# A change to a kernel

A Trainium2 kernel in Tile. Each change is traced through the code before it is run; then its result is given, and at the end why.

## The inputs

From the reference program:

~~~python
kernel_name = 'mk_conv_seq_d4_conv_nhwc128_d1afa3'
~~~

The reference program's inputs, by name, type and shape:

~~~text
x: float32 [4, 64, 64, 128]
L0_conv_qkv_w: float32 [128, 384]
L0_conv_qkv_b: float32 [384]
L0_conv_proj_w: float32 [128, 128]
L0_conv_proj_b: float32 [128]
L0_conv_rpb: float32 [4, 13, 13]
L0_conv_g1_w: float32 [128, 64]
L0_conv_g1_b: float32 [64]
L0_conv_g2_w: float32 [64, 1]
L0_conv_g2_b: float32 [1]
L1_conv_gn_scale: float32 [128]
L1_conv_gn_bias: float32 [128]
L1_conv_wq: float32 [128, 128]
L1_conv_bq: float32 [128]
L1_conv_wk: float32 [128, 128]
L1_conv_bk: float32 [128]
L1_conv_wv: float32 [128, 128]
L1_conv_bv: float32 [128]
L1_conv_wo: float32 [128, 128]
L1_conv_bo: float32 [128]
L2_conv_W_left: float32 [128, 128]
L2_conv_b_left: float32 [128]
L2_conv_W_right: float32 [128, 128]
L2_conv_b_right: float32 [128]
L2_conv_W_gate: float32 [128, 128]
L2_conv_b_gate: float32 [128]
L2_conv_W_eq: float32 [128, 128]
L2_conv_b_eq: float32 [128]
L2_conv_W_out: float32 [128, 128]
L2_conv_b_out: float32 [128]
L2_conv_ln_scale: float32 [128]
L2_conv_ln_bias: float32 [128]
L3_conv_Win: float32 [128, 512]
L3_conv_conv_w: float32 [256, 1, 3, 3]
L3_conv_conv_b: float32 [256]
L3_conv_Wxproj: float32 [256, 10]
L3_conv_dt_weight: float32 [4, 256, 8]
L3_conv_A_log: float32 [1024, 1]
L3_conv_D_param: float32 [1024]
L3_conv_dt_bias: float32 [1024]
L3_conv_gamma: float32 [256]
L3_conv_beta: float32 [256]
L3_conv_Wout: float32 [256, 128]
~~~

## The kernel

This version passes the check below. Parts that the changes do not touch are left out, as marked.

~~~python
from contextlib import ExitStack
import concourse.bass as bass
import concourse.tile as tile
from concourse import mybir
from concourse.masks import make_identity
from concourse._compat import with_exitstack
F32 = mybir.dt.float32
AF = mybir.ActivationFunctionType
ALU = mybir.AluOpType
AX = mybir.AxisListType
PSUM = bass.MemoryType.PSUM
DRAM = bass.MemoryType.DRAM
P = 128
B, H, W, C = 4, 64, 64, 128
L = H * W
NT = L // P
CH = 512
NCH = L // CH
HEADS, HD, KS = 4, 32, 7
NEG = -1.0e30
GH = 64
DI = 256
RANK = 8
NDBL = RANK + 2
MA = {}
MB = {}
COL = {}
ROW = {}
def _layout(into, parts):
    at = 0
    for name, n in parts:
        into[name] = (at, at + n)
        at += n
    return at
NMA = _layout(MA, [("qkv", 384), ("proj", 128), ("g1", GH), ("wq", 128), ("wk", 128), ("wv", 128), ("wo", 128),
                   ("left", 128), ("right", 128), ("gate", 128), ("eq", 128), ("out", 128), ("group", 128), ("cmask", 64)])
NMB = _layout(MB, [("win", 512), ("wout", 256), ("wx", 2 * NDBL)])
NCOL = _layout(COL, [("bq0", 1), ("bk0", 1), ("g1b", 1), ("g2w", 1), ("gn_s", 1), ("gn_b", 1), ("bq", 1), ("bk", 1),
                     ("b_left", 1), ("b_right", 1), ("b_gate", 1), ("b_eq", 1), ("ln_s", 1), ("ln_b", 1),
                     ("conv_b", 2), ("a_log", 8), ("d", 8), ("dt_b", 8), ("gamma", 2), ("beta", 2)])
NROW = _layout(ROW, [("bv0", 128), ("proj_b", 128), ("bv", 128), ("bo", 128), ("b_out", 128), ("g2b", 1)])
@with_exitstack
def conv_seq(ctx, tc, x, mata, matb, cols, rows, rpb, dtw, convw, sel, out):
# ... lines 44 to 46 left out
    dram = ctx.enter_context(tc.tile_pool(name="dram", bufs=1, space=DRAM))
    const = ctx.enter_context(tc.tile_pool(name="const", bufs=1))
    x3_d = [dram.tile([P, L], F32, name=f"x3_d{b}") for b in range(B)]
    ident = const.tile([P, P], F32, name="ident")
    make_identity(nc, ident)
    col = const.tile([P, NCOL], F32, name="col")
    nc.sync.dma_start(col, cols)
    def cl(name, i=0, n=1, p=P):
        a = COL[name][0] + i
        return col[0:p, a:a + n]
# ... lines 57 to 59 left out
def layers_0_to_2(ctx, tc, xf, mata, rows, rpb, ident, cl, dram, x3_d):
    nc = tc.nc
    wp = ctx.enter_context(tc.tile_pool(name="wa", bufs=1))
    big = ctx.enter_context(tc.tile_pool(name="big", bufs=1))
    tmp = ctx.enter_context(tc.tile_pool(name="tmp", bufs=2))
    sml = ctx.enter_context(tc.tile_pool(name="sml", bufs=3))
    psp = ctx.enter_context(tc.tile_pool(name="psA", bufs=1, space=PSUM))
    def ps_s(shape, name):
        return psp.tile(shape, F32, name=name, tag="s", bufs=4)
    def ps_t(shape, name):
        return psp.tile(shape, F32, name=name, tag="t", bufs=2)
    def ps_o(shape, name):
        return psp.tile(shape, F32, name=name, tag="o", bufs=2)
    ma = wp.tile([P, NMA], F32, name="ma")
    nc.sync.dma_start(ma, mata)
    row = wp.tile([P, NROW], F32, name="row")
    nc.scalar.dma_start(row, rows.partition_broadcast(P))
    def m(name, p=P):
        return ma[0:p, MA[name][0]:MA[name][1]]
    def rw(name, tiles=None):
        r = row[:, ROW[name][0]:ROW[name][1]]
        return r if tiles is None else r.unsqueeze(1).to_broadcast([P, tiles, r.shape[-1]])
    def ring(shape, name):
        return big.tile(shape, F32, name=name, tag="ring", bufs=5)
    def load_x(b):
        xt = ring([P, NT, C], f"x_{b}")
        src = xf[b].rearrange("(j p) c -> p j c", p=P)
        for g in range(4):
            nc.sync.dma_start(xt[:, 8 * g:8 * g + 8, :], src[:, 8 * g:8 * g + 8, :])
        return xt
    x_next = load_x(0)
    BR, BW = 2 * KS + 1, W + 12
    bt_d = dram.tile([HEADS, BR, W, BW], F32, name="bt_d")
    flat = bt_d.rearrange("h r q k -> (h r q k)")
    n_all = HEADS * BR * W * BW
    zero = tmp.tile([P, n_all // P // 24], F32, name="zero", tag="zero", bufs=1)
# ... lines 96 to 104 left out
    NJ = 2 * KS
    bias_e = wp.tile([P, HEADS, NJ, W], F32, name="bias_e")
    bias_g = wp.tile([P, HEADS, 8, W], F32, name="bias_g")
# ... lines 108 to 119 left out
    w_le = wp.tile([P, P], F32, name="w_le")
    nc.vector.tensor_tensor(w_le, m("left"), m("eq"), ALU.add)
    b_le = wp.tile([P, 1], F32, name="b_le")
    nc.vector.tensor_tensor(b_le, cl("b_left"), cl("b_eq"), ALU.add)
    b_rs = wp.tile([P, 1], F32, name="b_rs")
    nc.vector.tensor_scalar(b_rs, cl("b_right"), float(W), None, ALU.mult)
    ones = wp.tile([P, P], F32, name="ones")
    nc.vector.memset(ones, 1.0)
    wv_t = wp.tile([P, P], F32, name="wv_t")
    wvo = wp.tile([P, P], F32, name="wvo")
    vrow = wp.tile([P, C], F32, name="vrow")
    bqk = wp.tile([P, 2], F32, name="bqk")
    spread = wp.tile([P, 2, P], F32, name="spread")
# ... lines 133 to 150 left out
    def transpose_tiles(src, j0, dst, evac):
        pt = ps_t([P, 4, P], "pt")
        for k in range(4):
            nc.tensor.transpose(pt[:, k, :], src[:, j0 + k, :], ident)
        evac(dst, pt.rearrange("p k t -> p (k t)"))
    def window(i):
        if 2 <= i < NT - 2:
            return (2 * i - 3) * W, 512, lambda h: bias_g[:, h], [(0, i - 2 + k) for k in range(4)]
        if i < 2:
            j0, first, blocks = 6 - 2 * i, 0, [(1, k) for k in range(4)]
        else:
            first = H - KS
            j0, blocks = first - 2 * i + 6, [(0, NT - 4 + k) for k in range(4)]
        return first * W, KS * W, lambda h: bias_e[:, h, j0:j0 + KS, :], blocks
    def layer_0(b, xt):
        xT = ring([P, L], f"xT_{b}")
        qT = big.tile([P, L], F32, name=f"qT0_{b}", tag="qT")
        kT = big.tile([P, L], F32, name=f"kT0_{b}", tag="kT")
        v = big.tile([P, NT + 4, C], F32, name=f"v0_{b}", tag="v")
        graw = sml.tile([P, NT], F32, name="graw", tag="graw", bufs=1)
        gate = sml.tile([P, NT], F32, name="gate", tag="gate", bufs=1)
        q0, k0 = MA["qkv"][0], MA["qkv"][0] + C
        for n in range(NCH):
# ... lines 174 to 183 left out
            g1 = tmp.tile([GH, CH], F32, name="g1", tag="g1")
# ... lines 185 to 202 left out
        def bias_in(i):
            gb = tmp.tile([P, C], F32, name="gb", tag="gb")
            nc.gpsimd.tensor_scalar(gb, rw("proj_b"), gate[:, i:i + 1], 1.0, ALU.mult, ALU.mult)
            nc.gpsimd.tensor_tensor(xt[:, i, :], xt[:, i, :], gb, ALU.add)
        def pin(ins):
            return tc.keep_in_program_order(ins)
        pairs, tiles = {}, {}
        class Tile0:
            pass
        def score(i):
# ... lines 213 to 217 left out
            t.mx = sml.tile([P, HEADS], F32, name="mx0", tag="mx0", bufs=4)
            t.sm = sml.tile([P, HEADS], F32, name="sm0", tag="sm0", bufs=4)
# ... lines 220 to 232 left out
        def soften(i):
            t = tiles[i]
            for h in range(HEADS):
                pin(nc.scalar.activation(
                    t.pr[:, h], t.pr[:, h], AF.Exp, bias=t.mx[:, h:h + 1], accum_out=t.sm[:, h:h + 1]
                ))
        def normalise(i):
            t = tiles[i]
            pin(nc.vector.reciprocal(t.sm, t.sm))
            for h in range(HEADS):
                nc.gpsimd.tensor_scalar(t.pr[:, h], t.pr[:, h], t.sm[:, h:h + 1], 1.0, ALU.mult, ALU.mult)
        def by_key(i, heads, ev):
            t = tiles[i]
            if heads[0] == 0:
                t.prT = []
            for h in heads:
                pt = ps_t([P, 4, P], "pt0")
                for k in range(4):
                    n = min(P, t.nk - k * P)
                    pin(nc.tensor.transpose(pt[0:n, k, :], t.pr[:, h, k * P:k * P + n], ident))
                prT = tmp.tile([P, 4, P], F32, name="prT0", tag="c512", bufs=9)
                if t.nk == 512:
                    pin(ev(prT, pt))
                else:
                    pin(ev(prT[:, 0:3, :], pt[:, 0:3, :]))
                    pin(ev(prT[0:64, 3, :], pt[0:64, 3, :]))
                t.prT.append(prT)
        def value(i):
            t = tiles[i]
            po = ps_o([P, P], "po0")
            for k, (even, vt) in enumerate(t.blocks):
                n = min(P, t.nk - k * P)
                for h in range(HEADS):
                    hp = slice(HD * h, HD * h + HD)
                    pin(nc.tensor.matmul(
                        po[hp, :], lhsT=v[0:n, NT * even + vt, hp], rhs=t.prT[h][0:n, k, :],
                        start=(k == 0), stop=(k == 3),
                    ))
            t.oT = tmp.tile([P, P], F32, name="oT0", tag="oT")
            return pin(nc.scalar.copy(t.oT, po))
        def project(i):
            t = tiles.pop(i)
            pp = ps_o([P, C], "pp0")
            pin(nc.tensor.matmul(pp, lhsT=t.oT, rhs=m("proj"), start=True, stop=True))
            pin(nc.vector.scalar_tensor_tensor(xt[:, i, :], pp, gate[:, i:i + 1], xt[:, i, :], ALU.mult, ALU.add))
        for i in range(-3, NT + 2):
            if i + 3 < NT:
# ... lines 280 to 284 left out
            if 0 <= i < NT:
                by_key(i, (0, 1), nc.scalar.copy)
            if 0 <= i + 2 < NT:
                soften(i + 2)
# ... lines 289 to 292 left out
    def layer_1(b, xt):
        hT = ring([P, L], f"hT_{b}")
        st = sml.tile([P, NCH, 6], F32, name="st1", tag="st1", bufs=1)
        for n in range(NCH):
            cs = bass.ts(n, CH)
            transpose_tiles(xt, 4 * n, hT[:, cs], nc.scalar.copy)
            nc.vector.bn_stats(st[:, n, :], hT[:, cs])
        mv = sml.tile([P, 2], F32, name="mv1", tag="mv1", bufs=1)
        nc.vector.bn_aggr(mv, st)
        pm = ps_o([P, 1], "pm")
        nc.tensor.matmul(pm, lhsT=m("group"), rhs=mv[:, 0:1], start=True, stop=True)
        gm = sml.tile([P, 1], F32, name="gm", tag="gm", bufs=1)
        nc.vector.tensor_copy(gm, pm)
        dv = sml.tile([P, 1], F32, name="dv", tag="dv", bufs=1)
        nc.vector.tensor_tensor(dv, mv[:, 0:1], gm, ALU.subtract)
        vv = sml.tile([P, 1], F32, name="vv", tag="vv", bufs=1)
        nc.vector.scalar_tensor_tensor(vv, dv, dv, mv[:, 1:2], ALU.mult, ALU.add)
        pvar = ps_o([P, 1], "pvar")
        nc.tensor.matmul(pvar, lhsT=m("group"), rhs=vv, start=True, stop=True)
        sd = sml.tile([P, 1], F32, name="sd", tag="sd", bufs=1)
        nc.vector.tensor_scalar(sd, pvar, 1e-6, None, ALU.add)
        nc.scalar.activation(sd, sd, AF.Sqrt)
        ga = sml.tile([P, 1], F32, name="ga", tag="ga", bufs=1)
        nc.vector.reciprocal(ga, sd)
        nc.vector.tensor_tensor(ga, ga, cl("gn_s"), ALU.mult)
        qT = big.tile([P, L], F32, name=f"qT1_{b}", tag="qT")
        kT = big.tile([P, L], F32, name=f"kT1_{b}", tag="kT")
        v = big.tile([P, NT, C + 1], F32, name=f"v1_{b}", tag="v")
        nc.gpsimd.memset(v[:, :, C:C + 1], 1.0)
        for n in range(NCH):
            cs = bass.ts(n, CH)
            nc.vector.tensor_scalar(hT[:, cs], hT[:, cs], gm, ga, ALU.subtract, ALU.mult)
            pq = ps_s([P, CH], "pq1")
            nc.tensor.matmul(pq, lhsT=m("wq"), rhs=hT[:, cs], start=True, stop=True)
            nc.scalar.activation(qT[:, cs], pq, AF.Identity, bias=bqk[:, 0:1], scale=C ** -0.5)
            pk = ps_s([P, CH], "pk1")
            nc.tensor.matmul(pk, lhsT=m("wk"), rhs=hT[:, cs], start=True, stop=True)
            nc.scalar.activation(kT[:, cs], pk, AF.Identity, bias=bqk[:, 1:2])
            pv = ps_s([P, 4, C], "pv1")
            for k in range(4):
                nc.tensor.matmul(pv[:, k, :], lhsT=hT[:, bass.ts(4 * n + k, P)], rhs=wvo, start=True, stop=True)
            nc.vector.tensor_tensor(
                v[:, 4 * n:4 * n + 4, 0:C], pv, vrow.unsqueeze(1).to_broadcast([P, 4, C]), ALU.add
            )
        G = 4
        class Block:
            pass
        def start(i):
            k = Block()
            k.st = ring([P, NT, P], "st")
            k.mx = tmp.tile([P, 2 * G, P], F32, name="mx1", tag="mx1")
            return k
        def score(i, k, g):
            ps = ps_s([P, G, P], "sc1")
            for r in range(G):
                nc.tensor.matmul(
                    ps[:, r, :], lhsT=kT[:, bass.ts(G * g + r, P)], rhs=qT[:, bass.ts(i, P)], start=True, stop=True
                )
            nc.scalar.copy(k.st[:, G * g:G * g + G, :], ps)
            if g == 3:
                nc.vector.tensor_tensor(k.mx, k.st[:, 0:8, :], k.st[:, 8:16, :], ALU.max)
            elif g in (5, 7):
                nc.vector.tensor_tensor(k.mx, k.mx, k.st[:, 4 * g - 4:4 * g + 4, :], ALU.max)
        def soften(k):
# ... lines 357 to 359 left out
            pt = ps_t([P, P], "pt1")
            nc.tensor.transpose(pt, mx[:, 0, :], ident)
            nm = sml.tile([P, 1], F32, name="nm1", tag="nm1")
            nc.vector.tensor_reduce(nm, pt, AX.X, ALU.max, negate=True)
            dm = tmp.tile([P, P], F32, name="dm1", tag="dm1")
            nc.vector.tensor_scalar(dm, ident, nm, None, ALU.mult)
            pb = ps_t([P, P], "pb1")
            nc.tensor.matmul(pb, lhsT=ones, rhs=dm, start=True, stop=True)
            for h in range(2):
                part = k.st[:, 16 * h:16 * h + 16, :]
                nc.vector.tensor_tensor(part, part, pb.unsqueeze(1).to_broadcast([P, 16, P]), ALU.add)
                nc.scalar.activation(part, part, AF.Exp)
        def value(k, g):
            if g == 0:
                k.po = ps_o([P, C + 1], "po1")
            for j in range(G * g, G * g + G):
                nc.tensor.matmul(k.po, lhsT=k.st[:, j, :], rhs=v[:, j, :], start=(j == 0), stop=(j == NT - 1))
        def finish(i, k):
            ri = sml.tile([P, 1], F32, name="ri1", tag="ri1")
            nc.vector.reciprocal(ri, k.po[:, C:C + 1])
            nc.vector.scalar_tensor_tensor(xt[:, i, :], k.po[:, 0:C], ri, xt[:, i, :], ALU.mult, ALU.add)
        blocks = {}
        for i in range(NT + 2):
# ... lines 383 to 393 left out
    def layer_2(b, xt):
        mv = sml.tile([P, NT, 2], F32, name="mv2", tag="mv2", bufs=1)
        for n in range(NCH):
            xT = tmp.tile([P, CH], F32, name="x2T", tag="c512", bufs=9)
            transpose_tiles(xt, 4 * n, xT, nc.scalar.copy)
            rs = sml.tile([P, CH // W], F32, name="rs", tag="rs")
            nc.vector.tensor_reduce(rs, xT.rearrange("p (r w) -> p r w", w=W), AX.X, ALU.add)
            pr = ps_o([P, CH // W], "pr2")
            nc.tensor.matmul(pr, lhsT=m("right"), rhs=rs, start=True, stop=True)
            rt = sml.tile([P, CH // W], F32, name="rt", tag="rt")
            nc.vector.tensor_scalar(rt, pr, b_rs, None, ALU.add)
            pg = ps_s([P, CH], "pg2")
            nc.tensor.matmul(pg, lhsT=m("gate"), rhs=xT, start=True, stop=True)
            sg = tmp.tile([P, CH], F32, name="sg", tag="c512", bufs=9)
            nc.scalar.activation(sg, pg, AF.Sigmoid, bias=cl("b_gate"))
            pl = ps_s([P, CH], "pl2")
            nc.tensor.matmul(pl, lhsT=w_le, rhs=xT, start=True, stop=True)
            o1 = tmp.tile([P, CH], F32, name="o1", tag="c512", bufs=9)
            nc.vector.scalar_tensor_tensor(
                o1.rearrange("p (r w) -> p r w", w=W), pl.rearrange("p (r w) -> p r w", w=W), b_le,
                rt.unsqueeze(2).to_broadcast([P, CH // W, W]), ALU.add, ALU.mult,
            )
            nc.gpsimd.tensor_tensor(o1, o1, sg, ALU.mult)
            py = ps_s([P, 4, C], "py2")
            for k in range(4):
                nc.tensor.matmul(py[:, k, :], lhsT=o1[:, bass.ts(k, P)], rhs=m("out"), start=True, stop=True)
            xs = xt[:, 4 * n:4 * n + 4, :]
            nc.gpsimd.tensor_tensor(xs, xs, rw("b_out", 4), ALU.add)
            nc.vector.tensor_tensor(xs, py, xs, ALU.add)
            for k in range(4):
                st = sml.tile([P, 6], F32, name="st2", tag="st2")
                nc.vector.bn_stats(st, xt[:, 4 * n + k, :])
                nc.vector.bn_aggr(mv[:, 4 * n + k, :], st)
        rd = sml.tile([P, NT], F32, name="rd2", tag="rd2", bufs=1)
        nc.vector.tensor_scalar(rd, mv[:, :, 1], 1e-5, None, ALU.add)
        nc.scalar.activation(rd, rd, AF.Sqrt)
        nc.vector.reciprocal(rd, rd)
        for n in range(NCH):
            for j in range(4 * n, 4 * n + 4):
                nc.vector.tensor_scalar(
                    xt[:, j, :], xt[:, j, :], mv[:, j, 0:1], rd[:, j:j + 1], ALU.subtract, ALU.mult
                )
            x3 = tmp.tile([P, CH], F32, name="x3", tag="c512", bufs=9)
            transpose_tiles(
                xt, 4 * n, x3,
                lambda o, i: nc.vector.tensor_scalar(o, i, cl("ln_s"), cl("ln_b"), ALU.mult, ALU.add),
            )
            nc.sync.dma_start(x3_d[b][:, bass.ts(n, CH)], x3)
    for b in range(B):
        xt = x_next
# ... lines 444 to 448 left out
@with_exitstack
def layer_3(ctx, tc, of, matb, dtw, convw, sel, ident, cl, dram, x3_d):
    nc = tc.nc
    wp = ctx.enter_context(tc.tile_pool(name="wb", bufs=1))
    def stored(name):
        return [[dram.tile([P, L], F32, name=f"{name}{b}_{f}") for f in range(2)] for b in range(B)]
    ub_d, zf_d, y_d = stored("ub_d"), stored("zf_d"), [stored("yn_d"), stored("yt_d")]
    z_d = [dram.tile([P, L], F32, name=f"z_d{f}") for f in range(2)]
    bc_d = [[dram.tile([1, L], F32, name=f"bc_d{b}_{r}") for r in range(3)] for b in range(B)]
    mb = wp.tile([P, NMB], F32, name="mb")
    nc.sync.dma_start(mb, matb)
    win, wout, wx = (MB[k][0] for k in ("win", "wout", "wx"))
    dbl = wp.tile([P, L], F32, name="dbl")
    dt = wp.tile([P, DI], F32, name="dt")
    nc.sync.dma_start(dt, dtw)
    na = wp.tile([P, 2 * B], F32, name="na")
    nc.scalar.activation(na, cl("a_log", n=2 * B), AF.Exp)
    nc.vector.tensor_scalar(na, na, -1.0, None, ALU.mult)
    gw = wp.tile([P, 2, C], F32, name="gw")
    bw = wp.tile([P, C], F32, name="bw")
    eps = wp.tile([P, 1], F32, name="eps")
    nc.vector.memset(eps, 1e-5)
    def turned(t):
        return t.rearrange("p (i j) -> p j i", j=W)
    def at(t, order, lo, hi):
        t = t[:, ::-1] if order & 1 else t
        t = turned(t) if order & 2 else t.rearrange("p (i j) -> p i j", j=W)
        return t[:, lo // W:hi // W, :]
    def by_rows(t):
        return t.rearrange("p (i j) -> p i j", j=W)
    RC = CH // W
    taps_pe = [(0, 0), (0, -1), (0, 1)]
    taps_ve = [(-1, 0), (-1, -1), (-1, 1), (1, 0), (1, -1), (1, 1)]
    with tc.tile_pool(name="a", bufs=2) as ap, tc.tile_pool(name="psB", bufs=2, space=PSUM) as psp:
        for f in range(2):
            nc.vector.tensor_scalar(
                gw[:, f, :], mb[:, wout + C * f:wout + C * f + C], cl("gamma", f), None, ALU.mult
            )
        pb = psp.tile([P, C], F32, name="pb", tag="d")
        for f in range(2):
            bb = ap.tile([P, P], F32, name="bb", tag="bb", bufs=1)
            nc.vector.tensor_copy(bb, cl("beta", f).to_broadcast([P, P]))
            nc.tensor.matmul(pb, lhsT=bb, rhs=mb[:, wout + C * f:wout + C * f + C], start=(f == 0), stop=(f == 1))
        nc.vector.tensor_copy(bw, pb)
        share = ap.tile([P, P], F32, name="share", tag="bb", bufs=1)
        nc.vector.memset(share, 1.0 / DI)
        pg = psp.tile([P, C], F32, name="pg3", tag="d")
# ... lines 496 to 499 left out
        cw = ap.tile([P, 3, DI], F32, name="cw", tag="cw", bufs=1)
        nc.sync.dma_start(cw, convw[3:6].partition_broadcast(P))
        nc.vector.tensor_tensor(cw, cw, mb[:, win:win + DI].unsqueeze(1).to_broadcast([P, 3, DI]), ALU.mult)
        cc = ap.tile([P, 2, 9], F32, name="cc", tag="cc", bufs=1)
        for f in range(2):
            nc.scalar.dma_start(cc[:, f, :], convw[:, P * f:P * f + P].rearrange("t p -> p t"))
        zs = [ap.tile([P, L], F32, name=f"zs{f}", tag=f"zs{f}", bufs=1) for f in range(2)]
        xbs, us, bbs = {}, {}, {}
        def region(n, dy, dx):
            return max(0, -dy - RC * n), min(RC, H - dy - RC * n), max(0, -dx), min(W, W - dx)
        def project(b, n):
            if n == 0:
                xbs[b] = [ap.tile([P, H, W], F32, name=f"xb{f}", tag=f"xb{f}") for f in range(2)]
            x = ap.tile([P, RC, W], F32, name="x3T", tag="x3T", bufs=6)
            nc.sync.dma_start(x, by_rows(x3_d[b][:, bass.ts(n, CH)]))
            for f in range(2):
                pi = psp.tile([P, RC, W], F32, name="pi", tag="i")
                nc.tensor.matmul(pi, lhsT=mb[:, win + P * f:win + P * f + P], rhs=x, start=True, stop=True)
                nc.scalar.copy(xbs[b][f][:, RC * n:RC * n + RC, :], pi)
                pz = psp.tile([P, RC, W], F32, name="pz", tag="i")
                nc.tensor.matmul(pz, lhsT=mb[:, win + DI + P * f:win + DI + P * f + P], rhs=x, start=True, stop=True)
                zf = ap.tile([P, CH], F32, name="zf", tag="zf", bufs=3)
                nc.scalar.activation(by_rows(zf), pz, AF.Silu)
                nc.sync.dma_start(zf_d[b][f][:, bass.ts(n, CH)], zf)
            return x
        def convolve(b, n, x):
            pd = psp.tile([P, CH], F32, name="pd", tag="d")
            rows = slice(32 * b, 32 * b + NDBL)
            for f in range(2):
                xb = xbs[b][f]
                pc = psp.tile([P, RC, W], F32, name="pc", tag="c", bufs=4)
                for t, (dy, dx) in enumerate(taps_pe):
                    r0, r1, c0, c1 = region(n, dy, dx)
                    nc.tensor.matmul(
                        pc[:, r0:r1, c0:c1], lhsT=cw[:, 1 + dx, P * f:P * f + P],
                        rhs=x[:, r0:r1, c0 + dx:c1 + dx], start=(t == 0), stop=(t == 2),
                    )
                for dy, dx in taps_ve:
                    r0, r1, c0, c1 = region(n, dy, dx)
                    tap = 3 * (dy + 1) + dx + 1
                    nc.vector.scalar_tensor_tensor(
                        pc[:, r0:r1, c0:c1], xb[:, RC * n + r0 + dy:RC * n + r1 + dy, c0 + dx:c1 + dx],
                        cc[:, f, tap:tap + 1], pc[:, r0:r1, c0:c1], ALU.mult, ALU.add,
                    )
                u = us[b, n, f] = ap.tile([P, CH], F32, name="u", tag="u", bufs=20)
                nc.scalar.activation(u, pc.rearrange("p r w -> p (r w)"), AF.Silu, bias=cl("conv_b", f))
                d = cl("d", 2 * b + f)
                zv = at(zs[f], b, CH * n, CH * n + CH)
                if b == 0:
                    nc.scalar.activation(zv, by_rows(u), AF.Copy, scale=d)
                else:
                    du = ap.tile([P, CH], F32, name="du", tag="du")
                    nc.scalar.activation(du, u, AF.Copy, scale=d)
                    nc.gpsimd.tensor_tensor(zv, zv, by_rows(du), ALU.add)
                nc.tensor.matmul(
                    pd[rows, :], lhsT=mb[:, wx + NDBL * f:wx + NDBL * f + NDBL], rhs=u,
                    start=(f == 0), stop=(f == 1),
                )
            nc.vector.tensor_copy(dbl[rows, bass.ts(n, CH)], pd[rows, :])
            if n == NCH - 1:
                for r in range(2):
                    row = 32 * b + RANK + r
                    nc.sync.dma_start(bc_d[b][r], dbl[row:row + 1, :])
                nc.sync.dma_start(by_rows(bc_d[b][2])[0], turned(bc_d[b][1])[0])
                bbs[b] = ap.tile([P, L], F32, name="bb3", tag="bb3", bufs=1)
                nc.sync.dma_start(bbs[b], bc_d[b][0][0].partition_broadcast(P))
        def times_b(b, n, engine):
            cs = bass.ts(n, CH)
            for f in range(2):
                u = us.pop((b, n, f))
                engine.tensor_tensor(u, u, bbs[b][:, cs], ALU.mult)
                nc.sync.dma_start(ub_d[b][f][:, cs], u)
        chunks = [(b, n) for b in range(B) for n in range(NCH)]
        xs = {0: project(0, 0)}
        for j, (b, n) in enumerate(chunks):
            if j + 1 < len(chunks):
                xs[j + 1] = project(*chunks[j + 1])
            convolve(b, n, xs.pop(j))
            if b > 0:
                times_b(b - 1, n, nc.gpsimd)
        for n in range(NCH):
            times_b(B - 1, n, nc.vector if n & 1 else nc.gpsimd)
        for f in range(2):
            nc.sync.dma_start(z_d[f], zs[f])
    SC = 2 * CH
    NSC = L // SC
    with tc.tile_pool(name="y", bufs=1) as yp, tc.tile_pool(name="s", bufs=2) as sp, tc.tile_pool(
            name="psC", bufs=2, space=PSUM) as psp:
        def load_ub(f, k):
            ub = yp.tile([P, L], F32, name="ub", tag="ub", bufs=2)
            for g in range(2):
                half = bass.ts(g, L // 2)
                nc.sync.dma_start(ub[:, half], ub_d[k][f][:, half])
            return ub
        def load_c(k, t):
            cb = yp.tile([P, L], F32, name="cb", tag="cb", bufs=2)
            nc.sync.dma_start(cb, bc_d[k][1 + t][0].partition_broadcast(P))
            return cb
        def pairs():
            fks = [(f, k) for f in range(2) for k in range(B)]
            ub, cb = load_ub(0, 0), load_c(0, 0)
            for j, (f, k) in enumerate(fks):
                after = fks[j + 1] if j + 1 < len(fks) else None
                cs = [cb, load_c(k, 1)]
                ub_after = load_ub(*after) if after else None
                for p in range(2):
                    if p and after:
                        cb = load_c(after[1], 0)
                    for n in (reversed(range(NSC)) if k & 1 else range(NSC)):
                        yield [(f, k, 2 * p + j, n, ub, cs[p]) for j in range(2)]
                ub = ub_after
        def act(ins):
            return tc.keep_in_program_order(ins)
        def deltas(pair):
            pdt = psp.tile([P, 2, 2, CH], F32, name="pdt", tag="dt", bufs=1)
            for g in range(2):
                for j, (f, k, b, n, _, _) in enumerate(pair):
                    o, g0 = 32 * b, SC * n + CH * g
                    nc.tensor.matmul(
                        pdt[:, j, g, :], lhsT=dt[o:o + RANK, P * f:P * f + P],
                        rhs=at(dbl[o:o + RANK, :], k & 2, g0, g0 + CH), start=True, stop=True,
                    )
            parts = []
            for j, (f, k, b, n, ub, _) in enumerate(pair):
                kf = 2 * k + f
                de = sp.tile([P, SC], F32, name="de", tag="de", bufs=5)
                act(nc.scalar.activation(de, pdt[:, j].rearrange("p g t -> p (g t)"), AF.Softplus, bias=cl("dt_b", kf)))
                inp = sp.tile([P, SC], F32, name="inp", tag="inp", bufs=3)
                nc.gpsimd.tensor_tensor(
                    by_rows(inp), by_rows(de), at(ub, b ^ (k & 1), SC * n, SC * n + SC), ALU.mult
                )
                parts.append((de, inp))
            return parts
        def decay(step, de):
            f, k = step[0:2]
            h = psp.tile([P, SC], F32, name="h", tag="h")
            act(nc.scalar.activation(h, de, AF.Exp, scale=na[:, 2 * k + f:2 * k + f + 1]))
            return h
        ys, ends = {}, {}
        def back(f, k, b, n, ub, cb, inp, h):
            order = b ^ (k & 1)
            lo, hi = SC * n, SC * (n + 1)
            first, last = (NSC - 1, 0) if k & 1 else (0, NSC - 1)
            way = slice(None, None, -1) if k & 1 else slice(None)
            prev = 0.0 if n == first else ends[b]
            nc.vector.tensor_tensor_scan(h[:, way], h[:, way], inp[:, way], prev, ALU.mult, ALU.add)
            if n != last:
                ends[b] = sp.tile([P, 1], F32, name="end", tag="end", bufs=4)
                nc.vector.tensor_copy(ends[b], h[:, 0:1] if k & 1 else h[:, SC - 1:SC])
            c = (cb[:, ::-1] if order & 1 else cb)[:, lo:hi]
            if not k & 1 and n == first:
                ys[b] = yp.tile([P, L], F32, name="y", tag="y", bufs=4)
            y = ys[b][:, lo:hi]
            if k & 1:
                yo = sp.tile([P, SC], F32, name="yo", tag="yo")
                nc.vector.tensor_tensor(yo, h, c, ALU.mult)
                nc.gpsimd.tensor_tensor(y, y, yo, ALU.add)
                if n == last:
                    nc.sync.dma_start(y_d[k >> 1][b][f], ys[b])
            elif (b ^ k) & 2:
                nc.vector.tensor_tensor(y, h, c, ALU.mult)
            else:
                zi = sp.tile([P, SC], F32, name="zi", tag="zi")
                nc.sync.dma_start(zi, z_d[f][:, bass.ts(NSC - 1 - n if b & 1 else n, SC)])
                nc.vector.tensor_tensor(h, h, c, ALU.mult)
                nc.vector.tensor_tensor(y, h, zi[:, ::-1] if b & 1 else zi, ALU.add)
        todo = pairs()
        pair = next(todo)
        parts = deltas(pair)
        while pair:
            after = next(todo, None)
            coming = deltas(after) if after else None
            hs = [decay(step, de) for step, (de, _) in zip(pair, parts)]
            for step, (_, inp), h in zip(pair, parts, hs):
                back(*step, inp, h)
            pair, parts = after, coming
    with tc.tile_pool(name="o", bufs=2) as op, tc.tile_pool(name="psD", bufs=2, space=PSUM) as psp:
        for b in range(B):
            yt = op.tile([P, 2, L], F32, name="yt", tag="yt")
            for f in range(2):
                nc.sync.dma_start(yt[:, f, :], y_d[1][b][f])
            for n in range(NCH):
                cs = bass.ts(n, CH)
                yc = op.tile([P, 2, CH], F32, name="yc", tag="yc", bufs=4)
                zc = op.tile([P, 2, CH], F32, name="zc", tag="zc", bufs=4)
                for f in range(2):
                    nc.sync.dma_start(yc[:, f, :], y_d[0][b][f][:, cs])
                    nc.scalar.dma_start(zc[:, f, :], zf_d[b][f][:, cs])
                    yr = by_rows(yc[:, f, :])
                    nc.gpsimd.tensor_tensor(yr, yr, at(yt[:, f, :], 2, CH * n, CH * n + CH), ALU.add)
                nc.vector.tensor_tensor(yc, yc, zc, ALU.mult)
                py = psp.tile([P, 4, DI], F32, name="py", tag="y")
                mv = op.tile([P, 4, 2], F32, name="mv3", tag="mv3", bufs=3)
                po = psp.tile([P, 4, C], F32, name="po3", tag="o")
                for k in range(4):
                    ts = bass.ts(k, P)
                    for f in range(2):
                        nc.tensor.transpose(py[:, k, P * f:P * f + P], yc[:, f, ts], ident)
                    st = op.tile([P, 6], F32, name="st3", tag="st3", bufs=3)
                    nc.vector.bn_stats(st, py[:, k, :])
                    nc.vector.bn_aggr(mv[:, k, :], st)
                    for f in range(2):
                        nc.tensor.matmul(po[:, k, :], lhsT=yc[:, f, ts], rhs=gw[:, f, :], start=(f == 0), stop=(f == 1))
                rd = op.tile([P, 4], F32, name="rd3", tag="rd3", bufs=3)
                nc.scalar.activation(rd, mv[:, :, 1], AF.Sqrt, bias=eps)
                nc.vector.reciprocal(rd, rd)
                ot = op.tile([P, 4, C], F32, name="ot", tag="ot", bufs=3)
                for k in range(4):
                    nc.scalar.activation(ot[:, k, :], po[:, k, :], AF.Copy, scale=rd[:, k:k + 1])
                nc.gpsimd.tensor_tensor(ot, ot, bw.unsqueeze(1).to_broadcast([P, 4, C]), ALU.add)
                nc.sync.dma_start(of[b, CH * n:CH * n + CH, :].rearrange("(k p) c -> p k c", p=P), ot)
def packed(v):
    import numpy as np
    def put(n, parts, where):
        a = np.zeros((P, n), np.float32)
        for name, value in parts.items():
            value = value.reshape(value.shape[0], -1)
            a[0:value.shape[0], where[name][0]:where[name][1]] = value
        return a
    def halves(a):
        return a.reshape(-1, P).T
    group = np.kron(np.eye(32), np.full((4, 4), 0.25)).astype(np.float32)
    qc, kc = np.arange(W)[:, None], np.arange(W)[None, :]
    start = np.clip(qc - KS // 2, 0, W - KS)
    cmask = np.where((kc >= start) & (kc < start + KS), 0.0, NEG).astype(np.float32)
# ... lines 725 to 733 left out
    matb = put(NMB, {
        "win": L3("Win"),
        "wout": L3("Wout").reshape(2, P, C).transpose(1, 0, 2),
        "wx": L3("Wxproj").reshape(2, P, NDBL).transpose(1, 0, 2),
    }, MB)
    cols = put(NCOL, {
        "bq0": halves(L0("qkv_b"))[:, 0:1], "bk0": halves(L0("qkv_b"))[:, 1:2],
        "g1b": L0("g1_b")[:, None], "g2w": L0("g2_w"),
        "gn_s": halves(L1("gn_scale")), "gn_b": halves(L1("gn_bias")), "bq": halves(L1("bq")), "bk": halves(L1("bk")),
        "b_left": halves(L2("b_left")), "b_right": halves(L2("b_right")), "b_gate": halves(L2("b_gate")),
# ... lines 744 to 748 left out
    dtw[:, 0:RANK] = L3("dt_weight").transpose(0, 2, 1)
    rows = np.zeros((NROW,), np.float32)
    for name, value in {
        "bv0": L0("qkv_b")[2 * C:], "proj_b": L0("proj_b"), "bv": L1("bv"), "bo": L1("bo"),
        "b_out": L2("b_out"), "g2b": L0("g2_b"),
    }.items():
        rows[ROW[name][0]:ROW[name][1]] = value
    arrays = {
        "x": v["x"], "mata": mata, "matb": matb, "cols": cols, "rows": rows,
        "rpb": L0("rpb"), "dtw": dtw.reshape(P, DI),
        "convw": L3("conv_w").reshape(DI, 9).T, "sel": sel.reshape(P, 2, P),
    }
    return {k: np.ascontiguousarray(a) for k, a in arrays.items()}
def kernel(**inputs):
    import numpy as np
    import concourse.bacc as bacc
    from concourse.bass_utils import run_bass_kernel_spmd
    arrays = packed({k: np.asarray(a) for k, a in inputs.items()})
    nc = bacc.Bacc("TRN2", target_bir_lowering=False, num_devices=1)
    args = {
        k: nc.dram_tensor(f"in_{k}", a.shape, mybir.dt.from_np(a.dtype), kind="ExternalInput").ap()
        for k, a in arrays.items()
    }
    out = nc.dram_tensor("out", (B, H, W, C), F32, kind="ExternalOutput").ap()
    with tile.TileContext(nc) as tc:
        conv_seq(tc, **args, out=out)
    r = run_bass_kernel_spmd(nc, [{f"in_{k}": a for k, a in arrays.items()}], core_ids=[0])
    return r.results[0]["out"]
~~~

## The check

Each version is built for the chip and then run in the instruction-level simulator with its race detector on. The run must end, and the outputs must be finite and agree with the reference within bounds. A version can fail by a data race, a semaphore race, a deadlock, NaN or inf, wrong values, a read of memory that it has not written, or a refusal by the build. The simulator fills memory that was never written with NaN and refuses most reads of bytes that still belong to an earlier tile. Tile gives a tile its slot at its first write; tiles of one tag take their slots in the order in which the code first writes them, while other ready work may be reordered; a deadlock over slots is found when the kernel is built.

## Change 1, to the kernel above

~~~diff
--- before.py
+++ after.py
@@ -449,7 +449,9 @@
 @with_exitstack
 def layer_3(ctx, tc, of, matb, dtw, convw, sel, ident, cl, dram, x3_d):
     nc = tc.nc
-    wp = ctx.enter_context(tc.tile_pool(name="wb", bufs=1))
+    def pool(name, bufs=1, **kw):
+        return tc.tile_pool(name=name, bufs=bufs, reuse_waits="tile", **kw)
+    wp = ctx.enter_context(pool("wb"))
     def stored(name):
         return [[dram.tile([P, L], F32, name=f"{name}{b}_{f}") for f in range(2)] for b in range(B)]
     ub_d, zf_d, y_d = stored("ub_d"), stored("zf_d"), [stored("yn_d"), stored("yt_d")]
@@ -468,6 +470,13 @@
     bw = wp.tile([P, C], F32, name="bw")
     eps = wp.tile([P, 1], F32, name="eps")
     nc.vector.memset(eps, 1e-5)
+    ub_s, cb_s = [wp.tile([P, L], F32, name="ub_0")], [wp.tile([P, L], F32, name="cb_0")]
+    def load_ub(tile, f, k):
+        for g in range(2):
+            half = bass.ts(g, L // 2)
+            nc.sync.dma_start(tile[:, half], ub_d[k][f][:, half])
+    def load_c(tile, k, t):
+        nc.sync.dma_start(tile, bc_d[k][1 + t][0].partition_broadcast(P))
     def turned(t):
         return t.rearrange("p (i j) -> p j i", j=W)
     def at(t, order, lo, hi):
@@ -479,7 +488,8 @@
     RC = CH // W
     taps_pe = [(0, 0), (0, -1), (0, 1)]
     taps_ve = [(-1, 0), (-1, -1), (-1, 1), (1, 0), (1, -1), (1, 1)]
-    with tc.tile_pool(name="a", bufs=2) as ap, tc.tile_pool(name="psB", bufs=2, space=PSUM) as psp:
+    with pool("a", 2) as ap, pool("psB", 2, space=PSUM) as psp:
+        zs = [ap.tile([P, L], F32, name=f"zs{f}", tag=f"zs{f}", bufs=1) for f in range(2)]
         for f in range(2):
             nc.vector.tensor_scalar(
                 gw[:, f, :], mb[:, wout + C * f:wout + C * f + C], cl("gamma", f), None, ALU.mult
@@ -503,30 +513,26 @@
         cc = ap.tile([P, 2, 9], F32, name="cc", tag="cc", bufs=1)
         for f in range(2):
             nc.scalar.dma_start(cc[:, f, :], convw[:, P * f:P * f + P].rearrange("t p -> p t"))
-        zs = [ap.tile([P, L], F32, name=f"zs{f}", tag=f"zs{f}", bufs=1) for f in range(2)]
-        xbs, us, bbs = {}, {}, {}
+        xbs = [ap.tile([P, H, W], F32, name=f"xb{f}", tag=f"xb{f}", bufs=1) for f in range(2)]
+        us, bbs = {}, {}
         def region(n, dy, dx):
             return max(0, -dy - RC * n), min(RC, H - dy - RC * n), max(0, -dx), min(W, W - dx)
         def project(b, n):
-            if n == 0:
-                xbs[b] = [ap.tile([P, H, W], F32, name=f"xb{f}", tag=f"xb{f}") for f in range(2)]
             x = ap.tile([P, RC, W], F32, name="x3T", tag="x3T", bufs=6)
             nc.sync.dma_start(x, by_rows(x3_d[b][:, bass.ts(n, CH)]))
             for f in range(2):
                 pi = psp.tile([P, RC, W], F32, name="pi", tag="i")
                 nc.tensor.matmul(pi, lhsT=mb[:, win + P * f:win + P * f + P], rhs=x, start=True, stop=True)
-                nc.scalar.copy(xbs[b][f][:, RC * n:RC * n + RC, :], pi)
+                nc.scalar.copy(xbs[f][:, RC * n:RC * n + RC, :], pi)
                 pz = psp.tile([P, RC, W], F32, name="pz", tag="i")
                 nc.tensor.matmul(pz, lhsT=mb[:, win + DI + P * f:win + DI + P * f + P], rhs=x, start=True, stop=True)
-                zf = ap.tile([P, CH], F32, name="zf", tag="zf", bufs=3)
+                zf = ap.tile([P, CH], F32, name="zf", tag="zf", bufs=4)
                 nc.scalar.activation(by_rows(zf), pz, AF.Silu)
-                nc.sync.dma_start(zf_d[b][f][:, bass.ts(n, CH)], zf)
+                nc.scalar.dma_start(zf_d[b][f][:, bass.ts(n, CH)], zf)
             return x
         def convolve(b, n, x):
-            pd = psp.tile([P, CH], F32, name="pd", tag="d")
-            rows = slice(32 * b, 32 * b + NDBL)
             for f in range(2):
-                xb = xbs[b][f]
+                xb = xbs[f]
                 pc = psp.tile([P, RC, W], F32, name="pc", tag="c", bufs=4)
                 for t, (dy, dx) in enumerate(taps_pe):
                     r0, r1, c0, c1 = region(n, dy, dx)
@@ -551,11 +557,18 @@
                     du = ap.tile([P, CH], F32, name="du", tag="du")
                     nc.scalar.activation(du, u, AF.Copy, scale=d)
                     nc.gpsimd.tensor_tensor(zv, zv, by_rows(du), ALU.add)
-                nc.tensor.matmul(
-                    pd[rows, :], lhsT=mb[:, wx + NDBL * f:wx + NDBL * f + NDBL], rhs=u,
-                    start=(f == 0), stop=(f == 1),
-                )
-            nc.vector.tensor_copy(dbl[rows, bass.ts(n, CH)], pd[rows, :])
+            if n % 4 == 3:
+                pd = psp.tile([P, CH], F32, name="pd", tag="d")
+                for f in range(2):
+                    for g in range(4):
+                        nc.tensor.matmul(
+                            pd[32 * g:32 * g + NDBL, :], lhsT=mb[:, wx + NDBL * f:wx + NDBL * f + NDBL],
+                            rhs=us[b, n - 3 + g, f], start=(f == 0), stop=(f == 1),
+                        )
+                for g in range(4):
+                    nc.scalar.copy(
+                        dbl[32 * b:32 * b + NDBL, bass.ts(n - 3 + g, CH)], pd[32 * g:32 * g + NDBL, :]
+                    )
             if n == NCH - 1:
                 for r in range(2):
                     row = 32 * b + RANK + r
@@ -563,6 +576,9 @@
                 nc.sync.dma_start(by_rows(bc_d[b][2])[0], turned(bc_d[b][1])[0])
                 bbs[b] = ap.tile([P, L], F32, name="bb3", tag="bb3", bufs=1)
                 nc.sync.dma_start(bbs[b], bc_d[b][0][0].partition_broadcast(P))
+                if b == 1:
+                    load_ub(ub_s[0], 0, 0)
+                    load_c(cb_s[0], 0, 0)
         def times_b(b, n, engine):
             cs = bass.ts(n, CH)
             for f in range(2):
@@ -583,31 +599,23 @@
             nc.sync.dma_start(z_d[f], zs[f])
     SC = 2 * CH
     NSC = L // SC
-    with tc.tile_pool(name="y", bufs=1) as yp, tc.tile_pool(name="s", bufs=2) as sp, tc.tile_pool(
-            name="psC", bufs=2, space=PSUM) as psp:
-        def load_ub(f, k):
-            ub = yp.tile([P, L], F32, name="ub", tag="ub", bufs=2)
-            for g in range(2):
-                half = bass.ts(g, L // 2)
-                nc.sync.dma_start(ub[:, half], ub_d[k][f][:, half])
-            return ub
-        def load_c(k, t):
-            cb = yp.tile([P, L], F32, name="cb", tag="cb", bufs=2)
-            nc.sync.dma_start(cb, bc_d[k][1 + t][0].partition_broadcast(P))
-            return cb
+    yp = ctx.enter_context(pool("y"))
+    ub_s.append(yp.tile([P, L], F32, name="ub_1"))
+    cb_s.append(yp.tile([P, L], F32, name="cb_1"))
+    ys = [yp.tile([P, L], F32, name=f"y{b}") for b in reversed(range(B))][::-1]
+    with pool("s", 2) as sp, pool("psC", 2, space=PSUM) as psp:
         def pairs():
             fks = [(f, k) for f in range(2) for k in range(B)]
-            ub, cb = load_ub(0, 0), load_c(0, 0)
             for j, (f, k) in enumerate(fks):
                 after = fks[j + 1] if j + 1 < len(fks) else None
-                cs = [cb, load_c(k, 1)]
-                ub_after = load_ub(*after) if after else None
+                load_c(cb_s[1], k, 1)
+                if after:
+                    load_ub(ub_s[(j + 1) % 2], *after)
                 for p in range(2):
                     if p and after:
-                        cb = load_c(after[1], 0)
+                        load_c(cb_s[0], after[1], 0)
                     for n in (reversed(range(NSC)) if k & 1 else range(NSC)):
-                        yield [(f, k, 2 * p + j, n, ub, cs[p]) for j in range(2)]
-                ub = ub_after
+                        yield [(f, k, 2 * p + q, n, ub_s[j % 2], cb_s[p]) for q in range(2)]
         def act(ins):
             return tc.keep_in_program_order(ins)
         def deltas(pair):
@@ -624,7 +632,7 @@
                 kf = 2 * k + f
                 de = sp.tile([P, SC], F32, name="de", tag="de", bufs=5)
                 act(nc.scalar.activation(de, pdt[:, j].rearrange("p g t -> p (g t)"), AF.Softplus, bias=cl("dt_b", kf)))
-                inp = sp.tile([P, SC], F32, name="inp", tag="inp", bufs=3)
+                inp = sp.tile([P, SC], F32, name="inp", tag="inp", bufs=4)
                 nc.gpsimd.tensor_tensor(
                     by_rows(inp), by_rows(de), at(ub, b ^ (k & 1), SC * n, SC * n + SC), ALU.mult
                 )
@@ -635,7 +643,7 @@
             h = psp.tile([P, SC], F32, name="h", tag="h")
             act(nc.scalar.activation(h, de, AF.Exp, scale=na[:, 2 * k + f:2 * k + f + 1]))
             return h
-        ys, ends = {}, {}
+        ends = {}
         def back(f, k, b, n, ub, cb, inp, h):
             order = b ^ (k & 1)
             lo, hi = SC * n, SC * (n + 1)
@@ -647,14 +655,12 @@
                 ends[b] = sp.tile([P, 1], F32, name="end", tag="end", bufs=4)
                 nc.vector.tensor_copy(ends[b], h[:, 0:1] if k & 1 else h[:, SC - 1:SC])
             c = (cb[:, ::-1] if order & 1 else cb)[:, lo:hi]
-            if not k & 1 and n == first:
-                ys[b] = yp.tile([P, L], F32, name="y", tag="y", bufs=4)
             y = ys[b][:, lo:hi]
             if k & 1:
-                yo = sp.tile([P, SC], F32, name="yo", tag="yo")
+                yo = sp.tile([P, SC], F32, name="yo", tag="yo", bufs=3)
                 nc.vector.tensor_tensor(yo, h, c, ALU.mult)
                 nc.gpsimd.tensor_tensor(y, y, yo, ALU.add)
-                if n == last:
+                if n == last and (f, k) != (1, 3):
                     nc.sync.dma_start(y_d[k >> 1][b][f], ys[b])
             elif (b ^ k) & 2:
                 nc.vector.tensor_tensor(y, h, c, ALU.mult)
@@ -673,21 +679,27 @@
             for step, (_, inp), h in zip(pair, parts, hs):
                 back(*step, inp, h)
             pair, parts = after, coming
-    with tc.tile_pool(name="o", bufs=2) as op, tc.tile_pool(name="psD", bufs=2, space=PSUM) as psp:
+    with pool("o", 2) as op, pool("psD", 2, space=PSUM) as psp:
+        yts = [ub_s[0], cb_s[0], ub_s[1], cb_s[1]]
         for b in range(B):
-            yt = op.tile([P, 2, L], F32, name="yt", tag="yt")
-            for f in range(2):
-                nc.sync.dma_start(yt[:, f, :], y_d[1][b][f])
+            for g in range(2):
+                half = bass.ts(g, L // 2)
+                nc.sync.dma_start(yts[b][:, half], y_d[1][b][0][:, half])
+        for b in range(B):
             for n in range(NCH):
                 cs = bass.ts(n, CH)
                 yc = op.tile([P, 2, CH], F32, name="yc", tag="yc", bufs=4)
                 zc = op.tile([P, 2, CH], F32, name="zc", tag="zc", bufs=4)
                 for f in range(2):
                     nc.sync.dma_start(yc[:, f, :], y_d[0][b][f][:, cs])
-                    nc.scalar.dma_start(zc[:, f, :], zf_d[b][f][:, cs])
-                    yr = by_rows(yc[:, f, :])
-                    nc.gpsimd.tensor_tensor(yr, yr, at(yt[:, f, :], 2, CH * n, CH * n + CH), ALU.add)
-                nc.vector.tensor_tensor(yc, yc, zc, ALU.mult)
+                    nc.sync.dma_start(zc[:, f, :], zf_d[b][f][:, cs])
+                ysum = psp.tile([P, RC, W], F32, name="ysum", tag="s")
+                nc.tensor.matmul(ysum, lhsT=ident, rhs=by_rows(yc[:, 0, :]), start=True, stop=False)
+                nc.tensor.matmul(ysum, lhsT=ident, rhs=at(yts[b], 2, CH * n, CH * n + CH), start=False, stop=True)
+                nc.vector.tensor_tensor(yc[:, 0, :], ysum.rearrange("p r w -> p (r w)"), zc[:, 0, :], ALU.mult)
+                yr = by_rows(yc[:, 1, :])
+                nc.gpsimd.tensor_tensor(yr, yr, at(ys[b], 2, CH * n, CH * n + CH), ALU.add)
+                nc.vector.tensor_tensor(yc[:, 1, :], yc[:, 1, :], zc[:, 1, :], ALU.mult)
                 py = psp.tile([P, 4, DI], F32, name="py", tag="y")
                 mv = op.tile([P, 4, 2], F32, name="mv3", tag="mv3", bufs=3)
                 po = psp.tile([P, 4, C], F32, name="po3", tag="o")
~~~

### Trace

1. Hunks in order.
   - `pool()` wraps `tc.tile_pool` with `reuse_waits="tile"`. It serves pools wb, a, psB, y, s, psC, o and psD.
   - wb gains `ub_0` and `cb_0`, each [128,4096] F32. `load_ub` and `load_c` now fill a tile passed in.
   - `zs` is created earlier.
   - `xbs` becomes one pair of tiles (bufs=1) for all b.
   - zf goes to bufs=4, and its store moves to the scalar queue.
   - The `pd` matmuls are batched at `n % 4 == 3`, four quadrants in one bank, evacuated by `nc.scalar.copy`.
   - At `n == NCH - 1` and `b == 1`, ub_s[0] and cb_s[0] are preloaded.
   - Pool y outlives pool s. It holds ub_1, cb_1 and y0 to y3. `pairs` refills the fixed tiles.
   - inp goes to bufs=4 and yo to bufs=3. The store of ys for (f,k) = (1,3) is dropped.
   - The last phase loads `yts`, forms `ysum` on the PE for f=0, and reads `ys[b]` for f=1.

2. Space, pool s phase, bytes per partition.
   - wb: mb 3152, dbl 16384, dt 1024, na 32, gw 1024, bw 512, eps 4, ub_0 and cb_0 32768. Total 54900.
   - const: ident 512 and col 176.
   - y: six tiles of 16384, total 98304.
   - s: de 20480, inp 16384, yo 12288, zi 8192, plus small `end` tiles, about 57500.
   - The sum is about 211400 against about 208 KiB. It fits narrowly, with some padding on small tiles.
   - Pool a: zs 32768, xb 32768, u 40960, bb3 16384, x3T 12288, zf 8192, du 4096, cw 3072, small 600. That is about 151100, or 206700 with wb and const. It fits.

3. PSUM banks.
   - psB: i 2, c 4, d 2, total 8.
   - psC: pdt 4, h 2×2, total 8.
   - psD: s 2, y 2×2, o 2, total 8.
   - All of them fit exactly.

4. Single `xbs`: does project(b+1,0) overwrite rows still needed?
   - `project(*chunks[j + 1])` precedes `convolve(b, n, ...)`.
   - At (0,7), project(1,0) writes rows 0 to 7. convolve(0,7) reads rows 55 to 63.
   - The last reader of rows 0 to 7 is convolve(0,1), for row 7 at dy=-1, traced long before.
   - In the middle, project(1,4) writes rows 32 to 39, whose batch-0 readers ended at convolve(0,5).
   - Closed by the trace order.

5. Batched `pd`: do the u tiles live long enough, and do the accumulation groups hold?
   - At (b,3), `us[b, n - 3 + g, f]` covers n=0 to 3. Batch b's u tiles are popped and scaled only in batch b+1.
   - At (1,7) after convolve, the live set is 2 from batch 0 plus 16, so 18 of 20.
   - The eight matmuls run f=0 for g=0..3, then f=1. Each g is its own 32-partition quadrant. The Trainium skill's PSUM page clears `first_mm` bits per bank and quadrant, so g=1 does not clear g=0.
   - ScalarE may read PSUM, and dbl rows 32b..32b+9 receive chunks n-3+g. By n=7 all eight chunks are written before bc_d is stored.
   - Closed.

6. Preload at b == 1: are the DRAM bytes written by then?
   - The lines are `if b == 1:` and `load_ub(ub_s[0], 0, 0)`, inside convolve at n=7.
   - load_ub reads `ub_d[0][0]` in halves, columns 0 to 2047 and 2048 to 4095.
   - The only writer is `nc.sync.dma_start(ub_d[b][f][:, cs], u)` in times_b. For b=0 it is called as `times_b(b - 1, n, nc.gpsimd)`, after `convolve(b, n, xs.pop(j))` in the same trip.
   - In trip (1,0), convolve(1,0) is followed by times_b(0,0), which writes columns 0 to 511.
   - In trip (1,6), times_b(0,6) writes columns 3072 to 3583.
   - In trip (1,7), convolve(1,7) runs load_ub first. Only then does times_b(0,7) write columns 3584 to 4095.
   - The second half-load therefore reads 512 columns with no earlier writer. Dependencies follow the traced order, so the later store becomes a write-after-read and waits for the load. It cannot supply it.
   - No later code reloads ub_s[0] before j=0 uses it. `pairs` refills only `ub_s[(j + 1) % 2]`, which is ub_s[1] at j=0.
   - Finding: a read of never-written DRAM bytes on every schedule. The simulator holds NaN there.

7. Preload of cb_s[0]: `load_c(cb_s[0], 0, 0)` reads bc_d[0][1], stored at convolve(0,7). That is written in time. Closed.

8. Fixed `cb_s` in `pairs`: is a refill traced before the last read of the old value?
   - The main loop runs `after = next(todo, None)`, then `deltas(after)`, then `back` of the current pair.
   - With j=0 and the current pair p=0, n=3, `next` enters p=1 and runs `load_c(cb_s[0], after[1], 0)`, which is C of k=1.
   - The `back` of p=0, n=3 is traced afterwards and takes `c` from cb_s[0]. It gets the k=1 values where it needs k=0.
   - The same holds at the change of j for cb_s[1]. Before the change, each load made a new tile, so the old one stayed.
   - Finding: wrong C on the last superchunk of each pass, also on every schedule.

9. ub refills within `pairs`.
   - ub is read only in deltas. At the start of j, the last deltas of j-1 has been traced, so refilling ub_s[(j+1)%2] is ordered after it.
   - Closed.

10. Final phase.
    - y_d[1][b][0] is written at f=0, k=3 and loaded into yts[b]. ys[b] keeps f=1, k=3.
    - ysum sums two identity matmuls of [128,512], one bank, `start=True` then `start=False`. VectorE reads one PSUM input and one SBUF input. GpSimd touches SBUF only.
    - Closed.

11. bb3 with one slot: could step 6 become a hang instead?
    - The DMA into bbs[1] waits for times_b(0,7)'s multiplies, traced later. load_ub needs no bbs, and those multiplies do not need load_ub.
    - In times_b(0,7) only the ub_d store waits for load_ub, which is ready beforehand. No cycle appears.

12. Weighing.
    - The unwritten read in step 6 occurs in the first phase of layer 3, before the C mix-up of step 8, and is certain.
    - Its columns feed inp at n=3 of the first pass; NaN is the neighbouring label and wrong values the third.
    - Forecast: failure by the read of ub_d[0][0] columns 3584 to 4095 before any write.

Verdict before the run: it reads memory that it has not written, or goes out of bounds (chance of passing: 3 in 100).

### Result

The version produced NaN or inf.

~~~text
NonfiniteError: ub_d0_0_26899 has 65536 nan elements, 25%
~~~

## Trying a fix

Step 6: 65536 NaN elements are 128 × 512, 25% of a 128 × 2048 half of `ub_d[0][0]`, the unwritten columns 3584 to 4095. The preload must follow `times_b(0, 7)`. Step 8's early `cb_s` refills need mending too: each must follow the old pass's last `back`.

~~~diff
--- before.py
+++ after.py
@@ -577,7 +577,4 @@
                 bbs[b] = ap.tile([P, L], F32, name="bb3", tag="bb3", bufs=1)
                 nc.sync.dma_start(bbs[b], bc_d[b][0][0].partition_broadcast(P))
-                if b == 1:
-                    load_ub(ub_s[0], 0, 0)
-                    load_c(cb_s[0], 0, 0)
         def times_b(b, n, engine):
             cs = bass.ts(n, CH)
@@ -594,4 +591,7 @@
             if b > 0:
                 times_b(b - 1, n, nc.gpsimd)
+            if (b, n) == (1, NCH - 1):
+                load_ub(ub_s[0], 0, 0)
+                load_c(cb_s[0], 0, 0)
         for n in range(NCH):
             times_b(B - 1, n, nc.vector if n & 1 else nc.gpsimd)
@@ -609,12 +609,14 @@
             for j, (f, k) in enumerate(fks):
                 after = fks[j + 1] if j + 1 < len(fks) else None
-                load_c(cb_s[1], k, 1)
                 if after:
                     load_ub(ub_s[(j + 1) % 2], *after)
                 for p in range(2):
-                    if p and after:
-                        load_c(cb_s[0], after[1], 0)
                     for n in (reversed(range(NSC)) if k & 1 else range(NSC)):
                         yield [(f, k, 2 * p + q, n, ub_s[j % 2], cb_s[p]) for q in range(2)]
+                        if n == (NSC - 1 if k & 1 else 0):
+                            if p == 0:
+                                load_c(cb_s[1], k, 1)
+                            elif after:
+                                load_c(cb_s[0], after[1], 0)
         def act(ins):
             return tc.keep_in_program_order(ins)
~~~

The preload now follows all eight stores into `ub_d[0][0]`. Each `cb_s` refill is traced on the resume after a pass's first yield, when the other tile's last `back` is already traced and its next use lies at least two pairs ahead. No tile or byte is added. The remaining risk is a later fault, in slot reuse between the pools or in the last phase, that the NaN hid; the recount of both finds none. Chance of passing: 85 in 100.

The patched version passed the check.

The pass confirms that the moved preload reads only written columns. It does not show that step 8's fault would have failed the check, as the `cb_s` refills were not tested alone. By the code both are cured: each load keeps its tile and only comes later, the refills by one pair. `if b == 2:` inside `convolve` would also close the preload, a batch later. The patched version was not run on a chip.

## Why change 1 failed

Tile tracks dependencies in traced order, so a store coded after a load is a write-after-read: it waits for the load and cannot supply it. The same rule decides step 8: a refill coded before the last read of a fixed tile is what that read gets.

Before the change, `pairs` called `load_ub(0, 0)` after the whole producing phase, and each `load_c` made a new tile, so an early load left the old values alone.

A chip would be harmed too (not run): the columns would hold whatever bytes were there, and `inp` would be built from them.

The trace in hindsight. Step 6 decided it: it found the reading half-load, the late writer and the 512 missing columns, which the message confirms. The arithmetic of steps 2, 3 and 4 recounts.

Step 5, "popped and scaled only in batch b+1": false for b = 3, whose tiles are popped by the loop after the chunks.

Step 8, "of each pass": false. Refills hit 14 of 16 passes, since j = 7 has no `after`. The fault itself is real by the code; the message does not show it.

Step 12, "at n=3 of the first pass", holds for b = 0; b = 1 reads `ub` reversed, so it meets those columns at n = 0. The label in step 12 and the verdict was wrong: the run was reported as NaN, which step 12 ranked second to a read of unwritten memory.

Steps 2 and 3 count printed tiles only, since lines 57 to 59, where pool const is open, and lines 496 to 499, where pools a and psB are open, are left out.

To carry over. When a load is moved ahead into the producing loop, find the last store of the bytes it reads and check that this store is traced before the load, in an earlier trip or earlier in the same one. When a fresh tile becomes a fixed one, check that each refill is traced after the last read of the old values.
